# A change to a kernel

A Trainium2 kernel in raw Bass. Each change is traced through the code before it is run; then its result is given, and at the end why.

## The inputs

From the reference program:

~~~python
kernel_name = 'mk_adj_resnorm_d2_adj_r2_fd17ea'
_drawn_inputs = setup_inputs
def setup_inputs(seed: int=0):
    np.random.seed(seed)
    _w = jnp.asarray
    def _rec_inputs():
        import jax
        import jax.numpy as jnp
        _gk = jax.random.key(seed)
        x = -0.000125 + 0.9999 * jax.random.normal(jax.random.fold_in(_gk, 1), (8, 1024, 256), jnp.float32)
        _a = jax.random.bernoulli(jax.random.fold_in(_gk, 2), 0.00390625, (1024, 1024))
        _af = _a.astype(jnp.float32)
        adj = _af
        return (x, adj)
    x, adj = _rec_inputs()
    def _L0_gnn_setup():
        import jax, jax.numpy as jnp
        import numpy as np
        ALPHA = 0.2
        key = jax.random.key(seed)
        k0, k1, k2, k3 = jax.random.split(key, 4)
        B, N, C, F = (64, 512, 256, 256)
        x = jax.random.normal(k0, (B, N, C), dtype=jnp.float32)
        W = jax.random.normal(k1, (C, F), dtype=jnp.float32) * (1.414 / np.sqrt(C + F))
        a = jax.random.normal(k2, (2 * F, 1), dtype=jnp.float32) * (1.414 / np.sqrt(2 * F + 1))
        beta = jnp.ones((1,), dtype=jnp.float32)
        mask = (jax.random.uniform(k3, (N, N)) < 0.3).astype(jnp.float32)
        return {'x': x, 'W': W, 'a': a, 'beta': beta, 'mask': mask}
    _L0_gnn_all = _L0_gnn_setup()
    _L0_gnn_in = {k: v for k, v in _L0_gnn_all.items() if k in ('W', 'a', 'beta')}
    del _L0_gnn_all
    def _L1_gnn_setup():
        import jax, jax.numpy as jnp
        import numpy as np
        B, N, F_IN, F_OUT = (16, 1024, 256, 256)
        key = jax.random.key(seed)
        k1, k2, k3 = jax.random.split(key, 3)
        x = jax.random.normal(k1, (B, N, F_IN), dtype=jnp.float32)
        adj = jax.random.uniform(k2, (N, N), dtype=jnp.float32)
        bound = np.sqrt(6.0 / F_OUT)
        weight = jax.random.uniform(k3, (F_IN, F_OUT), dtype=jnp.float32, minval=-bound, maxval=bound)
        bias = jnp.zeros((F_OUT,), dtype=jnp.float32)
        return {'x': x, 'adj': adj, 'weight': weight, 'bias': bias}
    _L1_gnn_all = _L1_gnn_setup()
    _L1_gnn_in = {k: v for k, v in _L1_gnn_all.items() if k in ('weight', 'bias')}
    del _L1_gnn_all
    return {'x': x, 'adj': adj, 'L0_gnn_W': _L0_gnn_in['W'], 'L0_gnn_a': _L0_gnn_in['a'], 'L0_gnn_beta': _L0_gnn_in['beta'], 'L1_gnn_weight': _L1_gnn_in['weight'], 'L1_gnn_bias': _L1_gnn_in['bias']}
def setup_inputs(seed=0):
    import zlib
    import numpy as np
    out = dict(_drawn_inputs(seed))
    spreads = {'L1_gnn_bias': (0.0, 0.1)}
    factors = {'L0_gnn_a': 6.23}
    for name, (base, spread) in spreads.items():
        noise = np.random.default_rng([zlib.crc32(name.encode()), seed]).standard_normal(out[name].shape)
        drawn = base * np.exp(spread * noise) if base else spread * noise
        out[name] = jnp.asarray(drawn.astype(out[name].dtype))
    for name, factor in factors.items():
        out[name] = (out[name] * factor).astype(out[name].dtype)
    return out
~~~

## The kernel

This version passes the check below. Parts that the changes do not touch are left out, as marked.

~~~python
from contextlib import ExitStack
import concourse.bass as bass
import concourse.mybir as mybir
F32 = mybir.dt.float32
F32R = mybir.dt.float32r
ALU = mybir.AluOpType
ACT = mybir.ActivationFunctionType
AXX = mybir.AxisListType.X
P = 128
B, N, D = 8, 1024, 256
T = N // P
C = D // P
NT = B * T
PAIRS = T // 2
HALF = T // 2 * P
SLOPE = 0.2
EPS = 1e-5
TINY = 1.2e-38
ZR = 2
SR = 2
XS = 2 * T
def build(nc, x, xT, adj, adjT, W0, a, beta, W1, bias, out):
    with ExitStack() as ctx:
        def sb(name, shape, dt=F32):
            return ctx.enter_context(nc.sbuf_tensor(name, shape, dt))
        def pb(name):
            return ctx.enter_context(nc.psum_tensor(name, [P, 512], F32))
        def sem(name):
            return ctx.enter_context(nc.semaphore(name))
        def rings(columns):
            return [columns[:, i, :] for i in range(columns.shape[1])]
# ... lines 32 to 38 left out
        ident = sb("ident", [P, P])
# ... lines 40 to 45 left out
        neg_half = sb("neg_half", [P, T // 2])
        neg_one = sb("neg_one", [P, 2])
# ... lines 48 to 52 left out
        xT_sb = sb("xT_sb", [P, 2, C, 2 * P])
        xs_hi = sb("xs_hi", [P, C, 2 * P], F32R)
        xs_lo = sb("xs_lo", [P, C, 2 * P], F32R)
# ... lines 56 to 60 left out
        prob = sb("prob", [P, N])
# ... lines 62 to 66 left out
        o_var_eps, o_rstd, o_mean_rstd, o_shift = rings(sb("o_per_row", [P, 4, 2]))
        stats = sb("stats", [P, SR, 6])
        mv = sb("mv", [P, SR, 2])
        x1 = sb("x1", [P, XS, D])
        x1s_hi = sb("x1s_hi", [P, 2, D], F32R)
        x1s_lo = sb("x1s_lo", [P, 2, D], F32R)
        gt_hi = sb("gt_hi", [P, 2, C, HALF], F32R)
        gt_lo = sb("gt_lo", [P, 2, C, HALF], F32R)
        o_stats = sb("o_stats", [P, 2, 6])
        o_mv = sb("o_mv", [P, 2, 2])
        v12 = sb("v12", [P, C, 2])
# ... lines 78 to 82 left out
        bank_pt = [pb("bank_pt0"), pb("bank_pt1")]
        bank_att = pb("bank_att")
        bank_mix = pb("bank_mix")
        bank_acc = [pb(f"bank_acc{i}") for i in range(4)]
        x_in = [sem(f"x_in{s}") for s in range(XS // 2)]
        out_done = [sem(f"out_done{s}") for s in range(XS // 2)]
        xT_in = [sem(f"xT_in{q}") for q in range(2)]
# ... lines 90 to 94 left out
        v_done, w0_rounded, w1_rounded, w_split = sem("v_done"), sem("w0_rounded"), sem("w1_rounded"), sem("w_split")
        beta_done = sem("beta_done")
        adjT_rounded, adjT_split, adjT_checked = sem("adjT_rounded"), sem("adjT_split"), sem("adjT_checked")
# ... lines 98 to 101 left out
        x_rounded, x_split = sem("x_rounded"), sem("x_split")
        h_done, h_rounded, h_split = sem("h_done"), sem("h_rounded"), sem("h_split")
# ... lines 104 to 106 left out
        exp_done, prob_ready = sem("exp_done"), sem("prob_ready")
        pt_done, pt_rounded, pt_split = sem("pt_done"), sem("pt_rounded"), sem("pt_split")
        att_done, eu_done, em_done, elu_done = sem("att_done"), sem("eu_done"), sem("em_done"), sem("elu_done")
# ... lines 110 to 112 left out
        omean_rstd_done, oshift_done = sem("omean_rstd_done"), sem("oshift_done")
        x1s_done = sem("x1s_done")
        x1s_rounded, x1s_split, x1s_used = sem("x1s_rounded"), sem("x1s_split"), sem("x1s_used")
        gt_rounded, gt_split, product_done = sem("gt_rounded"), sem("gt_split"), sem("product_done")
        acc_done, r2_done, ostats_done, omv_done, ove_done, orstd_done, result_ready = (
            sem("acc_done"), sem("r2_done"), sem("ostats_done"), sem("omv_done"), sem("ove_done"),
            sem("orstd_done"), sem("result_ready"))
        def wait(eng, signal, count):
            if not isinstance(count, int) or count > 0:
                eng.wait_ge(signal, count)
        def live(b, t, shift=0):
            return not isinstance(b, int) or 0 <= T * b + t + shift < NT
        def batch_live(b):
            return not isinstance(b, int) or 0 <= b < B
        def steps(eng, step):
            for g in range(-T // 2, T):
                step(g // T, g // T // 2, g // T % 2, g % T)
            with eng.Fori(0, (B - 2) // 2) as i:
                for b, half, u in ((i * 2 + 1, i, 1), (i * 2 + 2, i + 1, 0)):
                    for t in range(T):
                        step(b, half, u, t)
            for b in (B - 1, B):
                for t in range(T):
                    step(b, b // 2, b % 2, t)
        def x0_part(buffer, q):
            return buffer[:, q // 2, :, q % 2 * 2 * P:(q % 2 + 1) * 2 * P]
        def deg_group(b, t):
            return {-1: 0, 2: 1}.get(T * b + t) if isinstance(b, int) else None
        def slot(u, t, shift=0):
            return (T * u + t + shift) % XS
        def adjT_step(b, t):
            k = T * b + t + 1 if isinstance(b, int) else -1
            return k if 0 <= k < T else None
        def deg_steps(b, t):
            g = T * b + t if isinstance(b, int) else T
            return (0, 1) if g == -T // 2 else (g + T // 2 + 1,) if -T // 2 < g < T // 2 - 1 else ()
# ... lines 149 to 151 left out
            def load_xT(b, q):
                m = b * PAIRS + q
                wait(sp, h_done, m - 1)
                sp.dma_start(xT_sb[:, q % 2, :, :], xT[m]).then_inc(xT_in[q % 2], 16)
            def load_x(b, u, q):
                s = slot(u, 2 * q)
                sp.dma_start(x1[:, s:s + 2, :], x[b * PAIRS + q]).then_inc(x_in[s // 2], 16)
# ... lines 159 to 210 left out
        def _(pool):
            pool.memset(neg_half[:, :], -0.5).then_inc(omean_rstd_done, 1)
            pool.memset(neg_one[:, :], -1.0).then_inc(result_ready, 1)
            pool.memset(ones[:, :], 1.0)
            pool.memset(ident[:, :], 0.0).then_inc(const_done, 1)
            pool.wait_ge(const_done, 1)
            pool.affine_select(out=ident[:, :], in_=ident[:, :], compare_op=ALU.not_equal, fill=1.0, base=0,
                               pattern=[[-1, P]], channel_multiplier=1).then_inc(const_done, 1)
            pool.wait_ge(const_done, 2)
            def rest_of_x(b, q):
                pool.wait_ge(x_rounded, b * PAIRS + q + 1)
                pool.tensor_tensor(xs_lo[:, :, :], xT_sb[:, q % 2, :, :], xs_hi[:, :, :].bitcast(F32),
                                   ALU.subtract).then_inc(x_split, 1)
            def step(b, half, u, t):
                n = b * T + t
                if batch_live(b + 1) and t == 0:
                    rest_of_x(b + 1, 0)
                if live(b, t, -2):
                    k, s = (t - 2) % T, slot(u, t, -2)
                    wait(pool, x1s_used, n - 3)
                    if isinstance(b, int) and n in (2, 6):
                        pool.wait_ge(dis_ready, n // 4 + 1)
                    pool.wait_ge(x1_ready, n - 1)
                    if live(b, t, -1):
                        pool.wait_ge(r_done, n)
                    pool.tensor_tensor(elu[:, :], x1[:, s, :], dis[:, k:k + 1].to_broadcast([P, D]),
                                       ALU.mult).then_inc(x1s_done, 1)
                    pool.wait_ge(x1s_rounded, n - 1)
                    pool.wait_ge(x1s_done, n - 1)
                    pool.tensor_tensor(x1s_lo[:, t % 2, :], elu[:, :], x1s_hi[:, t % 2, :].bitcast(F32),
                                       ALU.subtract).then_inc(x1s_split, 1)
                if batch_live(b - 1) and t >= 4:
                    m = (b - 1) * PAIRS + t - 3
                    pool.wait_ge(result_ready, m)
                    pool.wait_ge(ove_done, m)
                    pool.tensor_tensor(o_rstd[:, :], o_var_eps[:, :], neg_half[:, 0:2], ALU.pow).then_inc(orstd_done, 1)
                    pool.wait_ge(orstd_done, m)
                    pool.tensor_tensor(o_mean_rstd[:, :], o_mv[:, :, 0], o_rstd[:, :],
                                       ALU.mult).then_inc(omean_rstd_done, 1)
                    pool.wait_ge(omean_rstd_done, m + 1)
                    pool.tensor_tensor(o_shift[:, :], o_mean_rstd[:, :], neg_one[:, :], ALU.mult).then_inc(oshift_done, 1)
                if live(b, t, -1):
                    k = (t - 1) % SR
                    one = slice(k, k + 1)
                    pool.wait_ge(ve_done, n)
                    pool.tensor_tensor(rstd[:, one], var_eps[:, one], neg_half[:, 0:1], ALU.pow).then_inc(rstd_done, 1)
                    pool.wait_ge(rstd_done, n)
                    pool.tensor_tensor(mean_rstd[:, one], mv[:, k, 0:1], rstd[:, one],
                                       ALU.mult).then_inc(mean_rstd_done, 1)
                    pool.wait_ge(mean_rstd_done, n)
                    pool.tensor_tensor(shift[:, one], mean_rstd[:, one], neg_one[:, 0:1],
                                       ALU.mult).then_inc(shift_done, 1)
                if live(b, t, -2):
                    s = slot(u, t, -2)
                    if isinstance(b, int) and n == 2:
                        pool.wait_ge(bias_in, 16)
                    pool.wait_ge(x1s_split, n - 1)
                    pool.tensor_tensor(x1[:, s, :], x1[:, s, :], bias_bc[:, :], ALU.add).then_inc(x1b_done, 1)
                if live(b, t):
                    s = slot(u, t)
                    pool.wait_ge(x_in[s // 2], (half + 1) * 16)
                    pool.wait_ge(elu_done, n + 1)
                    pool.tensor_tensor(x1[:, s, :], x1[:, s, :], elu[:, :], ALU.add).then_inc(r_done, 1)
                if batch_live(b + 1) and t < 3:
                    rest_of_x(b + 1, t + 1)
                i = deg_group(b, t)
                if i is not None:
                    cols = slice(4 * i, 4 * i + 4)
                    pool.wait_ge(deg_clamped, i + 1)
                    pool.tensor_tensor(dis[:, cols], deg[:, cols], neg_half[:, :], ALU.pow).then_inc(deg_rooted, 1)
            steps(pool, step)
        @block.scalar
        def _(act):
            act.wait_ge(w0_in, 16)
            nc.scalar.activation(w0_hi[:, :, :], w0_raw, ACT.Copy).then_inc(w0_rounded, 1)
            def round_h(b, par, q):
                act.wait_ge(h_done, b * PAIRS + q + 1)
                nc.scalar.activation(h_hi[:, par, 2 * q:2 * q + 2, :], bank_mix[:, :].rearrange(
                    "p (j d) -> p j d", j=2), ACT.Copy).then_inc(h_rounded, 1)
            def normalize_out(b, u, q):
                act.wait_ge(oshift_done, b * PAIRS + q + 1)
                for i in range(2):
                    s = slot(u, 2 * q + i)
                    last = nc.scalar.activation(x1[:, s, :], x1[:, s, :], ACT.Identity,
                                                scale=o_rstd[:, i:i + 1], bias=o_shift[:, i:i + 1])
                last.then_inc(result_ready, 1)
            def round_gt(b, i):
                if i == 0:
                    act.wait_ge(acc_done, b + 1)
                else:
                    act.wait_ge(x1s_used, b * T + T)
                for c in range(C):
                    nc.scalar.activation(gt_hi[:, i, c, :], bank_acc[2 * i + c][:, :], ACT.Copy).then_inc(gt_rounded, 1)
            def copy_s2(b, i):
                if i == 0:
                    wait(act, z_ready, b * T)
                act.wait_ge(s2row_done, b * 2 + i + 1)
                nc.scalar.activation(s2b[:, i * HALF:(i + 1) * HALF], bank_mix[:, :], ACT.Copy).then_inc(s2b_ready, 1)
            for q in range(PAIRS):
                act.wait_ge(h_done, q + 1)
                nc.scalar.activation(h_hi[:, 0, 2 * q:2 * q + 2, :], bank_acc[q][:, :].rearrange(
                    "p (j d) -> p j d", j=2), ACT.Copy).then_inc(h_rounded, 1)
            act.wait_ge(w1_in, 16)
            nc.scalar.activation(w1_hi[:, :, :], w1_raw, ACT.Copy).then_inc(w1_rounded, 1)
            def step(b, half, u, t):
                n = b * T + t
                if batch_live(b + 1) and t == 5:
                    copy_s2(b + 1, 0)
                if live(b, t, -2):
                    k, s = (t - 2) % T, slot(u, t, -2)
                    if isinstance(b, int) and n in (2, 6):
                        act.wait_ge(dis_ready, n // 4 + 1)
                    wait(act, x1s_used, n - 3)
                    act.wait_ge(x1_ready, n - 1)
                    nc.scalar.activation(x1s_hi[:, t % 2, :], x1[:, s, :], ACT.Copy,
# ... lines 326 to 328 left out
                if live(b, t, 1):
                    k = (t + 1) % SR
                    wait(act, pt_done, n * 2 + 2)
                    act.wait_ge(negmax_done, n + 2)
                    nc.scalar.activation(prob[:, :], score[:, k % ZR, :], ACT.Exp,
                                         bias=neg_max[:, k:k + 1],
                                         accum_out=row_sum[:, k:k + 1]).then_inc(exp_done, 1)
                if batch_live(b + 1) and t < 4:
                    round_h(b + 1, 1 - u, t)
                if batch_live(b + 1) and t == 5:
                    copy_s2(b + 1, 1)
                if live(b, t):
                    act.wait_ge(att_done, n + 1)
                    wait(act, r_done, n)
                    if live(b, t, -2):
                        act.wait_ge(x1s_split, n - 1)
                    nc.scalar.activation(elu[:, :], bank_att[:, 0:D], ACT.Exp,
                                         scale=inv_sum[:, t % SR:t % SR + 1]).then_inc(eu_done, 1)
                if batch_live(b - 1) and t == 2:
                    round_gt(b - 1, 1)
                if live(b, t, 1):
                    for i in range(2):
                        act.wait_ge(pt_done, n * 2 + 3 + i)
                        nc.scalar.activation(pt_hi[:, 4 * i:4 * i + 4, :], bank_pt[i][:, :].rearrange(
                            "p (k q) -> p k q", k=4), ACT.Copy).then_inc(pt_rounded, 1)
                if live(b, t, -1):
# ... lines 355 to 360 left out
                if live(b, t, 3):
# ... lines 362 to 364 left out
                        act.wait_ge(s2b_ready, b * 2 + 4)
                    if isinstance(b, int) and n == -2:
                        act.wait_ge(w_split, 2)
                    wait(act, exp_done, n + 2)
                    nc.scalar.activation(score[:, (t + 3) % ZR, :], s2b[:, :], ACT.Identity,
                                         bias=s12[:, par, tz, 0:1]).then_inc(z_ready, 1)
                k = adjT_step(b, t)
                if k is not None:
                    act.wait_ge(adjT_split, k + 1)
                    nc.scalar.activation(adjT_raw[k % 2], adjT_lo[:, k, :].bitcast(F32), ACT.Abs,
                                         accum_out=rest_sum[:, k:k + 1]).then_inc(adjT_checked, 1)
            steps(act, step)
        @block.vector
        def _(dve):
# ... lines 379 to 387 left out
            dve.wait_ge(w0_rounded, 1)
            dve.tensor_tensor(w0_lo[:, :, :], w0_raw, w0_hi[:, :, :].bitcast(F32), ALU.subtract).then_inc(w_split, 1)
            def split_x(b, q):
                m = b * PAIRS + q
                dve.wait_ge(xT_in[q % 2], (b * 2 + q // 2 + 1) * 16)
                if isinstance(b, int) and b == 0:
                    dve.tensor_copy(x0_part(gt_hi, q), xT_sb[:, q % 2, :, :]).then_inc(x_rounded, 1)
                    dve.wait_ge(x_rounded, m + 1)
                    dve.tensor_tensor(x0_part(gt_lo, q), xT_sb[:, q % 2, :, :],
                                      x0_part(gt_hi, q).bitcast(F32), ALU.subtract).then_inc(x_split, 1)
                else:
                    dve.wait_ge(h_done, m)
                    dve.tensor_copy(xs_hi[:, :, :], xT_sb[:, q % 2, :, :]).then_inc(x_rounded, 1)
            def rest_of_h(b, par, q, bank):
                dve.wait_ge(h_rounded, b * PAIRS + q + 1)
                dve.tensor_tensor(h_lo[:, par, 2 * q:2 * q + 2, :], bank[:, :].rearrange("p (j d) -> p j d", j=2),
                                  h_hi[:, par, 2 * q:2 * q + 2, :].bitcast(F32), ALU.subtract).then_inc(h_split, 1)
            def rest_of_gt(b, i):
                for c in range(C):
                    dve.wait_ge(gt_rounded, b * 4 + 2 * i + c + 1)
                    dve.tensor_tensor(gt_lo[:, i, c, :], bank_acc[2 * i + c][:, :], gt_hi[:, i, c, :].bitcast(F32),
                                      ALU.subtract).then_inc(gt_split, 1)
            def residual(b, u, q):
                if q == 0:
                    dve.wait_ge(x1b_done, b * T + T)
                dve.wait_ge(product_done, b * PAIRS + q + 1)
                for j in range(2):
                    m = 2 * q + j
                    s = slot(u, m)
                    dve.scalar_tensor_tensor(out=x1[:, s, :], in0=bank_mix[:, j * D:(j + 1) * D],
                                             scalar=dis[:, m:m + 1], in1=x1[:, s, :], op0=ALU.mult,
                                             op1=ALU.add).then_inc(r2_done, 1)
            def step(b, half, u, t):
                n = b * T + t
                out_pair = batch_live(b - 1) and 3 <= t < 7
                if batch_live(b + 1) and t == 0:
                    split_x(b + 1, 0)
                if batch_live(b - 1) and t == 2:
                    rest_of_gt(b - 1, 0)
                if live(b, t, -1):
                    dve.wait_ge(stats_done, n)
                if live(b, t, 2):
                    k = (t + 2) % ZR
                    dve.wait_ge(z_ready, n + 3)
                    dve.scalar_tensor_tensor(out=score[:, k, :], in0=score[:, k, :], scalar=SLOPE,
                                             in1=score[:, k, :], op0=ALU.mult, op1=ALU.max).then_inc(leaky_done, 1)
                if live(b, t, -1):
                    k = (t - 1) % SR
                    dve.bn_aggr(mv[:, k, :], stats[:, k, :]).then_inc(mv_done, 1)
                    if live(b, t, 2):
                        dve.wait_ge(leaky_done, n + 3)
                    dve.wait_ge(mv_done, n)
                    dve.tensor_scalar(var_eps[:, k:k + 1], mv[:, k, 1:2], EPS, None, ALU.add).then_inc(ve_done, 1)
                if live(b, t, 1):
                    k, m = (t + 1) % SR, (t + 1) % T
# ... lines 443 to 446 left out
                    dve.scalar_tensor_tensor(out=prob[:, m * P:(m + 1) * P], in0=beta_ident[:, :],
                                             scalar=row_sum[:, k:k + 1], in1=prob[:, m * P:(m + 1) * P],
                                             op0=ALU.mult, op1=ALU.add).then_inc(prob_ready, 1)
                if live(b, t, 2):
                    k = (t + 2) % SR
# ... lines 452 to 459 left out
                if live(b, t):
                    dve.wait_ge(eu_done, n + 1)
                    dve.tensor_scalar(elu[:, :], elu[:, :], 1.0, -1.0,
                                      ALU.min, ALU.add).then_inc(em_done, 1)
                if batch_live(b + 1) and live(b, t) and t < 4:
                    dve.tensor_copy(s12[:, 1 - u, 2 * t:2 * t + 2, :],
                                    bank_att[:, D:D + 4].rearrange("p (j v) -> p j v", v=2)).then_inc(s_ready, 1)
                if live(b, t, 2):
                    k = (t + 2) % SR
                    dve.wait_ge(max_done, n + 3)
                    dve.tensor_scalar(neg_max[:, k:k + 1], row_max[:, k:k + 1], -1.0, None,
                                      ALU.mult).then_inc(negmax_done, 1)
                if live(b, t):
                    e = elu[:, :]
                    dve.wait_ge(em_done, n + 1)
                    dve.scalar_tensor_tensor(out=e, in0=bank_att[:, 0:D], scalar=inv_sum[:, t % SR:t % SR + 1],
                                             in1=e, op0=ALU.mult, op1=ALU.max).then_inc(elu_done, 1)
                if batch_live(b + 1) and t < 4:
                    rest_of_h(b + 1, 1 - u, t, bank_mix)
                if live(b, t, 1):
                    for i in range(2):
                        dve.wait_ge(pt_rounded, n * 2 + 3 + i)
                        dve.tensor_tensor(pt_lo[:, 4 * i:4 * i + 4, :], bank_pt[i][:, :].rearrange(
                            "p (k q) -> p k q", k=4), pt_hi[:, 4 * i:4 * i + 4, :].bitcast(F32),
                            ALU.subtract).then_inc(pt_split, 1)
                if batch_live(b + 1) and t < 3:
                    split_x(b + 1, t + 1)
                if out_pair:
                    q = t - 3
                    residual(b - 1, 1 - u, q)
                    for i in range(2):
                        s = slot(1 - u, 2 * q + i)
                        dve.wait_ge(r2_done, b * T - T + 2 * q + i + 1)
                        dve.bn_stats(o_stats[:, i, :], x1[:, s, :]).then_inc(ostats_done, 1)
                    dve.wait_ge(omean_rstd_done, b * PAIRS - PAIRS + q + 1)
                    dve.wait_ge(ostats_done, b * T - T + 2 * q + 2)
                if live(b, t):
                    k = t % SR
                    dve.wait_ge(r_done, n + 1)
                    dve.bn_stats(stats[:, k, :], x1[:, slot(u, t), :]).then_inc(stats_done, 1)
                if out_pair:
                    for i in range(2):
                        dve.bn_aggr(o_mv[:, i, :], o_stats[:, i, :]).then_inc(omv_done, 1)
                    dve.wait_ge(omv_done, b * T - T + 2 * (t - 3) + 2)
                    dve.tensor_scalar(o_var_eps[:, :], o_mv[:, :, 1], EPS, None, ALU.add).then_inc(ove_done, 1)
                if batch_live(b - 1) and t == 2:
                    rest_of_gt(b - 1, 1)
                k = adjT_step(b, t)
                if k is not None:
                    dve.wait_ge(adjT_in[k % 2], 16 * (k // 2 + 1))
                    dve.tensor_copy(adjT_hi[:, k, :], adjT_raw[k % 2]).then_inc(adjT_rounded, 1)
                    dve.wait_ge(adjT_rounded, k + 1)
                    dve.tensor_tensor(adjT_lo[:, k, :], adjT_raw[k % 2], adjT_hi[:, k, :].bitcast(F32),
                                      ALU.subtract).then_inc(adjT_split, 1)
                for m in deg_steps(b, t):
                    dve.wait_ge(adj_in[m], 16)
                    dve.reduce_sum(deg[:, m:m + 1], adj_sb[:, m, :], AXX).then_inc(deg_done, 1)
                i = deg_group(b, t)
                if i is not None:
                    cols = slice(4 * i, 4 * i + 4)
                    dve.wait_ge(deg_done, 4 * i + 4)
                    dve.tensor_scalar(deg_pos[:, cols], deg[:, cols], 0.0, None, ALU.is_gt)
                    dve.tensor_scalar(deg[:, cols], deg[:, cols], TINY, None, ALU.max).then_inc(deg_clamped, 1)
                i = deg_group(b, t - 1)
                if i is not None:
# ... lines 525 to 534 left out
            for q in range(PAIRS):
                split_x(0, q)
                if q:
                    rest_of_h(0, 0, q - 1, bank_acc[q - 1])
            dve.wait_ge(h_done, PAIRS)
            dve.tensor_copy(s12[:, 0, :, :], bank_mix[:, 0:2 * T].rearrange("p (j v) -> p j v", v=2)).then_inc(s_ready, PAIRS)
            rest_of_h(0, 0, PAIRS - 1, bank_acc[PAIRS - 1])
            dve.wait_ge(w1_rounded, 1)
            dve.tensor_tensor(w1_lo[:, :, :], w1_raw, w1_hi[:, :, :].bitcast(F32), ALU.subtract).then_inc(w_split, 1)
            dve.wait_ge(const_done, 2)
            dve.wait_ge(beta_in, 16)
            dve.tensor_scalar(beta_ident[:, :], ident[:, :], beta_bc[:, :], None, ALU.mult).then_inc(beta_done, 1)
            steps(dve, step)
        @block.tensor
        def _(pe):
            def product(bank, lhs, rhs, pieces, first=True, last=True, skip=False):
                passes = [(l, r, p) for p in pieces for l, r in ((0, 0), (0, 1), (1, 0))]
                for j, (l, r, p) in enumerate(passes):
                    mm = pe.matmul(bank, lhs[l](p), rhs[r](p), start=first and j == 0,
                                   stop=last and j == len(passes) - 1, skip_group_check=skip)
                return mm
            def make_h(b, q, parts, bank, bank_s, s_at, s_first):
                pe.wait_ge(x_split, b * PAIRS + q + 1)
                for j in range(2):
                    cols = slice(j * P, (j + 1) * P)
                    at = s_at + 2 * j
                    for c in range(C):
                        pe.matmul(bank_s[:, at:at + 2], xT_sb[:, q % 2, c, cols], v12[:, c, :],
                                  start=s_first and c == 0, stop=c == C - 1, skip_group_check=not s_first)
                for j in range(2):
                    cols = slice(j * P, (j + 1) * P)
                    x_parts = [lambda c, s=s: s[:, c, cols] for s in parts]
                    mm = product(bank[:, j * D:(j + 1) * D], x_parts,
                                 [lambda c, w=w: w[:, c, :] for w in (w0_hi, w0_lo)], range(C))
                mm.then_inc(h_done, 1)
            def s2_rows(b, par, i):
                if i == 0:
                    pe.wait_ge(s_ready, b * PAIRS + PAIRS)
                for j in range(4):
                    mm = pe.transpose(bank_mix[:, j * P:(j + 1) * P],
                                      s12[:, par, 4 * i + j, 1:2].to_broadcast([P, P]), ident[:, :])
                mm.then_inc(s2row_done, 1)
            def attend(u, i):
                return product(bank_att[:, 0:D], [lambda k, p=p: p[:, k, :] for p in (pt_hi, pt_lo)],
                               [lambda k, h=h: h[:, u, k, 0:D] for h in (h_hi, h_lo)],
                               range(4 * i, 4 * i + 4), first=i == 0, last=i == 1)
            def accumulate(par, k, i, need_rest_value):
                def one_pass(l, r, first=False, last=False):
                    for c in range(C):
                        mm = pe.matmul(bank_acc[2 * i + c][:, :], l[:, par, c * P:(c + 1) * P],
                                       r[:, k, i * HALF:(i + 1) * HALF], start=first and k == 0,
                                       stop=last and k == T - 1)
                    return mm
                one_pass(x1s_hi, adjT_hi, first=True)
                if need_rest_value is None:
                    one_pass(x1s_hi, adjT_lo)
                else:
                    with pe.If(need_rest_value != 0):
                        one_pass(x1s_hi, adjT_lo)
                mm = one_pass(x1s_lo, adjT_hi, last=True)
                return mm
            def times_w1(q):
                for j in range(2):
                    cols = slice((q % 2 * 2 + j) * P, (q % 2 * 2 + j + 1) * P)
                    mm = product(bank_mix[:, j * D:(j + 1) * D],
                                 [lambda c, g=g: g[:, q // 2, c, cols] for g in (gt_hi, gt_lo)],
                                 [lambda c, w=w: w[:, c, :] for w in (w1_hi, w1_lo)], range(C))
                mm.then_inc(product_done, 1)
            pe.wait_ge(v_done, 1)
            pe.wait_ge(w_split, 1)
            for q in range(PAIRS):
                make_h(0, q, [x0_part(g, q) for g in (gt_hi, gt_lo)], bank_acc[q], bank_mix, 4 * q, True)
            pe.wait_ge(const_done, 2)
            loaded = []
            def rest_flag(b):
                return None if isinstance(b, int) and b < 1 else loaded[0]
            def step(b, half, u, t):
                n = b * T + t
                if live(b, t, -3):
                    k = (t - 3) % T
                    if k == 0:
                        wait(pe, gt_split, b * 4)
                    accumulate((t - 1) % 2, k, 1, rest_flag(b)).then_inc(x1s_used, 1)
                if batch_live(b + 1) and t == 5:
                    if isinstance(b, int) and b == 0:
                        pe.wait_ge(h_split, 2 * PAIRS)
                    wait(pe, r2_done, b * T - T + 4)
                    s2_rows(b + 1, 1 - u, 0)
                if live(b, t):
                    if t == 0:
                        pe.wait_ge(h_split, b * PAIRS + PAIRS)
                    wait(pe, elu_done, n)
                    pe.wait_ge(pt_split, n * 2 + 1)
                    attend(u, 0)
                if batch_live(b + 1) and t < 4:
                    if t > 0:
                        pe.wait_ge(h_split, b * PAIRS + PAIRS + t)
                    make_h(b + 1, t, [xs_hi, xs_lo], bank_mix, bank_att, D, False)
                if batch_live(b + 1) and t == 5:
                    pe.wait_ge(s2b_ready, b * 2 + 3)
                    s2_rows(b + 1, 1 - u, 1)
                if live(b, t):
                    pe.wait_ge(pt_split, n * 2 + 2)
                    attend(u, 1).then_inc(att_done, 1)
                if batch_live(b - 1) and 3 <= t < 7:
                    q = t - 3
                    if batch_live(b + 1) and t == 3:
                        pe.wait_ge(h_split, b * PAIRS + 2 * PAIRS)
                    elif batch_live(b + 1) and t == 5:
                        pe.wait_ge(s2b_ready, b * 2 + 4)
                    elif t > 3:
                        pe.wait_ge(r2_done, b * T - T + 2 * q)
                    if q % 2 == 0:
                        pe.wait_ge(gt_split, b * 4 - 2 + q)
                    times_w1(q)
                if live(b, t, 1):
                    pe.wait_ge(prob_ready, n + 2)
                    for i in range(2):
                        for j in range(4):
                            k = 4 * i + j
                            mm = pe.transpose(bank_pt[i][:, j * P:(j + 1) * P], prob[:, k * P:(k + 1) * P],
                                              ident[:, :])
                        mm.then_inc(pt_done, 1)
                if live(b, t, -2):
                    k = (t - 2) % T
                    if isinstance(b, int) and n - 2 < T:
                        pe.wait_ge(adjT_split, k + 1)
                    if k == 0:
                        wait(pe, gt_split, b * 4 - 2)
                    pe.wait_ge(x1s_split, n - 1)
                    mm = accumulate(t % 2, k, 0, rest_flag(b))
                    if k == T - 1:
                        mm.then_inc(acc_done, 1)
                if isinstance(b, int) and n == T - 1:
                    pe.wait_ge(rest_any_done, 1)
                    pe.wait_ge(s2b_ready, 4)
                    pe.matmul(bank_mix[0:1, 0:T], ones[:, :], rest_any[:, :], start=True,
                              stop=True).then_inc(rest_count_done, 1)
                    pe.wait_ge(need_rest_ready, 1)
                    loaded.append(pe.value_load(need_rest[0:1, 0:1], min_val=0, max_val=1))
            steps(pe, step)
def kernel(x, adj, L0_gnn_W, L0_gnn_a, L0_gnn_beta, L1_gnn_weight, L1_gnn_bias):
# ... lines 677 to 695 left out
    args = [nc.dram_tensor(name, v.shape, mybir.dt.from_np(v.dtype), kind="ExternalInput").ap()
            for name, v in arrays.items()]
    out = nc.dram_tensor("out_d", (pairs, P, 2, D), F32, kind="ExternalOutput").ap()
# ... lines 699 to 702 left out
~~~

## The check

Each version is built for the chip and then run in the instruction-level simulator with its race detector on. The run must end, and the outputs must be finite and agree with the reference within bounds. A version can fail by a data race, a semaphore race, a deadlock, NaN or inf, wrong values, a read of memory that it has not written, or a refusal by the build. The simulator fills memory that was never written with NaN and refuses most reads of bytes that still belong to an earlier tile.

## Change 1, to the kernel above

~~~diff
--- before.py
+++ after.py
@@ -223,8 +223,8 @@
                                    ALU.subtract).then_inc(x_split, 1)
             def step(b, half, u, t):
                 n = b * T + t
-                if batch_live(b + 1) and t == 0:
-                    rest_of_x(b + 1, 0)
+                if batch_live(b + 1) and t < 4:
+                    rest_of_x(b + 1, t)
                 if live(b, t, -2):
                     k, s = (t - 2) % T, slot(u, t, -2)
                     wait(pool, x1s_used, n - 3)
@@ -239,16 +239,6 @@
                     pool.wait_ge(x1s_done, n - 1)
                     pool.tensor_tensor(x1s_lo[:, t % 2, :], elu[:, :], x1s_hi[:, t % 2, :].bitcast(F32),
                                        ALU.subtract).then_inc(x1s_split, 1)
-                if batch_live(b - 1) and t >= 4:
-                    m = (b - 1) * PAIRS + t - 3
-                    pool.wait_ge(result_ready, m)
-                    pool.wait_ge(ove_done, m)
-                    pool.tensor_tensor(o_rstd[:, :], o_var_eps[:, :], neg_half[:, 0:2], ALU.pow).then_inc(orstd_done, 1)
-                    pool.wait_ge(orstd_done, m)
-                    pool.tensor_tensor(o_mean_rstd[:, :], o_mv[:, :, 0], o_rstd[:, :],
-                                       ALU.mult).then_inc(omean_rstd_done, 1)
-                    pool.wait_ge(omean_rstd_done, m + 1)
-                    pool.tensor_tensor(o_shift[:, :], o_mean_rstd[:, :], neg_one[:, :], ALU.mult).then_inc(oshift_done, 1)
                 if live(b, t, -1):
                     k = (t - 1) % SR
                     one = slice(k, k + 1)
@@ -260,6 +250,16 @@
                     pool.wait_ge(mean_rstd_done, n)
                     pool.tensor_tensor(shift[:, one], mean_rstd[:, one], neg_one[:, 0:1],
                                        ALU.mult).then_inc(shift_done, 1)
+                if batch_live(b - 1) and t >= 4:
+                    m = (b - 1) * PAIRS + t - 3
+                    pool.wait_ge(result_ready, m)
+                    pool.wait_ge(ove_done, m)
+                    pool.tensor_tensor(o_rstd[:, :], o_var_eps[:, :], neg_half[:, 0:2], ALU.pow).then_inc(orstd_done, 1)
+                    pool.wait_ge(orstd_done, m)
+                    pool.tensor_tensor(o_mean_rstd[:, :], o_mv[:, :, 0], o_rstd[:, :],
+                                       ALU.mult).then_inc(omean_rstd_done, 1)
+                    pool.wait_ge(omean_rstd_done, m + 1)
+                    pool.tensor_tensor(o_shift[:, :], o_mean_rstd[:, :], neg_one[:, :], ALU.mult).then_inc(oshift_done, 1)
                 if live(b, t, -2):
                     s = slot(u, t, -2)
                     if isinstance(b, int) and n == 2:
@@ -271,8 +271,6 @@
                     pool.wait_ge(x_in[s // 2], (half + 1) * 16)
                     pool.wait_ge(elu_done, n + 1)
                     pool.tensor_tensor(x1[:, s, :], x1[:, s, :], elu[:, :], ALU.add).then_inc(r_done, 1)
-                if batch_live(b + 1) and t < 3:
-                    rest_of_x(b + 1, t + 1)
                 i = deg_group(b, t)
                 if i is not None:
                     cols = slice(4 * i, 4 * i + 4)
@@ -314,8 +312,6 @@
             nc.scalar.activation(w1_hi[:, :, :], w1_raw, ACT.Copy).then_inc(w1_rounded, 1)
             def step(b, half, u, t):
                 n = b * T + t
-                if batch_live(b + 1) and t == 5:
-                    copy_s2(b + 1, 0)
                 if live(b, t, -2):
                     k, s = (t - 2) % T, slot(u, t, -2)
                     if isinstance(b, int) and n in (2, 6):
@@ -333,10 +329,8 @@
                     nc.scalar.activation(prob[:, :], score[:, k % ZR, :], ACT.Exp,
                                          bias=neg_max[:, k:k + 1],
                                          accum_out=row_sum[:, k:k + 1]).then_inc(exp_done, 1)
-                if batch_live(b + 1) and t < 4:
-                    round_h(b + 1, 1 - u, t)
                 if batch_live(b + 1) and t == 5:
-                    copy_s2(b + 1, 1)
+                    copy_s2(b + 1, 0)
                 if live(b, t):
                     act.wait_ge(att_done, n + 1)
                     wait(act, r_done, n)
@@ -344,8 +338,10 @@
                         act.wait_ge(x1s_split, n - 1)
                     nc.scalar.activation(elu[:, :], bank_att[:, 0:D], ACT.Exp,
                                          scale=inv_sum[:, t % SR:t % SR + 1]).then_inc(eu_done, 1)
-                if batch_live(b - 1) and t == 2:
-                    round_gt(b - 1, 1)
+                if batch_live(b + 1) and t < 4:
+                    round_h(b + 1, 1 - u, t)
+                if batch_live(b + 1) and t == 5:
+                    copy_s2(b + 1, 1)
                 if live(b, t, 1):
                     for i in range(2):
                         act.wait_ge(pt_done, n * 2 + 3 + i)
@@ -368,6 +364,8 @@
                     wait(act, exp_done, n + 2)
                     nc.scalar.activation(score[:, (t + 3) % ZR, :], s2b[:, :], ACT.Identity,
                                          bias=s12[:, par, tz, 0:1]).then_inc(z_ready, 1)
+                if batch_live(b - 1) and t == 2:
+                    round_gt(b - 1, 1)
                 k = adjT_step(b, t)
                 if k is not None:
                     act.wait_ge(adjT_split, k + 1)
@@ -419,11 +417,22 @@
                                              op1=ALU.add).then_inc(r2_done, 1)
             def step(b, half, u, t):
                 n = b * T + t
-                out_pair = batch_live(b - 1) and 3 <= t < 7
+                out_pair = batch_live(b - 1) and t >= 4
                 if batch_live(b + 1) and t == 0:
                     split_x(b + 1, 0)
                 if batch_live(b - 1) and t == 2:
                     rest_of_gt(b - 1, 0)
+                if batch_live(b - 1) and t == 3:
+                    rest_of_gt(b - 1, 1)
+                if out_pair:
+                    q = t - 4
+                    residual(b - 1, 1 - u, q)
+                    for i in range(2):
+                        s = slot(1 - u, 2 * q + i)
+                        dve.wait_ge(r2_done, b * T - T + 2 * q + i + 1)
+                        dve.bn_stats(o_stats[:, i, :], x1[:, s, :]).then_inc(ostats_done, 1)
+                    dve.wait_ge(omean_rstd_done, b * PAIRS - PAIRS + q + 1)
+                    dve.wait_ge(ostats_done, b * T - T + 2 * q + 2)
                 if live(b, t, -1):
                     dve.wait_ge(stats_done, n)
                 if live(b, t, 2):
@@ -431,6 +440,11 @@
                     dve.wait_ge(z_ready, n + 3)
                     dve.scalar_tensor_tensor(out=score[:, k, :], in0=score[:, k, :], scalar=SLOPE,
                                              in1=score[:, k, :], op0=ALU.mult, op1=ALU.max).then_inc(leaky_done, 1)
+                if out_pair:
+                    for i in range(2):
+                        dve.bn_aggr(o_mv[:, i, :], o_stats[:, i, :]).then_inc(omv_done, 1)
+                    dve.wait_ge(omv_done, b * T - T + 2 * q + 2)
+                    dve.tensor_scalar(o_var_eps[:, :], o_mv[:, :, 1], EPS, None, ALU.add).then_inc(ove_done, 1)
                 if live(b, t, -1):
                     k = (t - 1) % SR
                     dve.bn_aggr(mv[:, k, :], stats[:, k, :]).then_inc(mv_done, 1)
@@ -474,36 +488,20 @@
                     dve.wait_ge(em_done, n + 1)
                     dve.scalar_tensor_tensor(out=e, in0=bank_att[:, 0:D], scalar=inv_sum[:, t % SR:t % SR + 1],
                                              in1=e, op0=ALU.mult, op1=ALU.max).then_inc(elu_done, 1)
-                if batch_live(b + 1) and t < 4:
-                    rest_of_h(b + 1, 1 - u, t, bank_mix)
                 if live(b, t, 1):
                     for i in range(2):
                         dve.wait_ge(pt_rounded, n * 2 + 3 + i)
                         dve.tensor_tensor(pt_lo[:, 4 * i:4 * i + 4, :], bank_pt[i][:, :].rearrange(
                             "p (k q) -> p k q", k=4), pt_hi[:, 4 * i:4 * i + 4, :].bitcast(F32),
                             ALU.subtract).then_inc(pt_split, 1)
+                if batch_live(b + 1) and t < 4:
+                    rest_of_h(b + 1, 1 - u, t, bank_mix)
                 if batch_live(b + 1) and t < 3:
                     split_x(b + 1, t + 1)
-                if out_pair:
-                    q = t - 3
-                    residual(b - 1, 1 - u, q)
-                    for i in range(2):
-                        s = slot(1 - u, 2 * q + i)
-                        dve.wait_ge(r2_done, b * T - T + 2 * q + i + 1)
-                        dve.bn_stats(o_stats[:, i, :], x1[:, s, :]).then_inc(ostats_done, 1)
-                    dve.wait_ge(omean_rstd_done, b * PAIRS - PAIRS + q + 1)
-                    dve.wait_ge(ostats_done, b * T - T + 2 * q + 2)
                 if live(b, t):
                     k = t % SR
                     dve.wait_ge(r_done, n + 1)
                     dve.bn_stats(stats[:, k, :], x1[:, slot(u, t), :]).then_inc(stats_done, 1)
-                if out_pair:
-                    for i in range(2):
-                        dve.bn_aggr(o_mv[:, i, :], o_stats[:, i, :]).then_inc(omv_done, 1)
-                    dve.wait_ge(omv_done, b * T - T + 2 * (t - 3) + 2)
-                    dve.tensor_scalar(o_var_eps[:, :], o_mv[:, :, 1], EPS, None, ALU.add).then_inc(ove_done, 1)
-                if batch_live(b - 1) and t == 2:
-                    rest_of_gt(b - 1, 1)
                 k = adjT_step(b, t)
                 if k is not None:
                     dve.wait_ge(adjT_in[k % 2], 16 * (k // 2 + 1))
@@ -553,14 +551,15 @@
                     mm = pe.matmul(bank, lhs[l](p), rhs[r](p), start=first and j == 0,
                                    stop=last and j == len(passes) - 1, skip_group_check=skip)
                 return mm
-            def make_h(b, q, parts, bank, bank_s, s_at, s_first):
+            def make_s(b, q, bank, at, first):
+                pe.wait_ge(xT_in[q % 2], (b * 2 + q // 2 + 1) * 16)
+                for j in range(2):
+                    for c in range(C):
+                        pe.matmul(bank[:, at + 2 * j:at + 2 * j + 2], xT_sb[:, q % 2, c, j * P:(j + 1) * P],
+                                  v12[:, c, :], start=first and c == 0, stop=c == C - 1,
+                                  skip_group_check=not first)
+            def make_h(b, q, parts, bank):
                 pe.wait_ge(x_split, b * PAIRS + q + 1)
-                for j in range(2):
-                    cols = slice(j * P, (j + 1) * P)
-                    at = s_at + 2 * j
-                    for c in range(C):
-                        pe.matmul(bank_s[:, at:at + 2], xT_sb[:, q % 2, c, cols], v12[:, c, :],
-                                  start=s_first and c == 0, stop=c == C - 1, skip_group_check=not s_first)
                 for j in range(2):
                     cols = slice(j * P, (j + 1) * P)
                     x_parts = [lambda c, s=s: s[:, c, cols] for s in parts]
@@ -601,41 +600,63 @@
                                  [lambda c, w=w: w[:, c, :] for w in (w1_hi, w1_lo)], range(C))
                 mm.then_inc(product_done, 1)
             pe.wait_ge(v_done, 1)
-            pe.wait_ge(w_split, 1)
             for q in range(PAIRS):
-                make_h(0, q, [x0_part(g, q) for g in (gt_hi, gt_lo)], bank_acc[q], bank_mix, 4 * q, True)
+                make_s(0, q, bank_mix, 4 * q, True)
+                if q == 0:
+                    pe.wait_ge(w_split, 1)
+                make_h(0, q, [x0_part(g, q) for g in (gt_hi, gt_lo)], bank_acc[q])
             pe.wait_ge(const_done, 2)
             loaded = []
             def rest_flag(b):
                 return None if isinstance(b, int) and b < 1 else loaded[0]
             def step(b, half, u, t):
                 n = b * T + t
-                if live(b, t, -3):
-                    k = (t - 3) % T
-                    if k == 0:
-                        wait(pe, gt_split, b * 4)
-                    accumulate((t - 1) % 2, k, 1, rest_flag(b)).then_inc(x1s_used, 1)
+                if live(b, t):
+                    if t == 0:
+                        pe.wait_ge(h_split, b * PAIRS + PAIRS)
+                    wait(pe, elu_done, n)
+                    pe.wait_ge(pt_split, n * 2 + 1)
+                    attend(u, 0)
+                    if batch_live(b + 1) and t < 4:
+                        make_s(b + 1, t, bank_att, D, False)
                 if batch_live(b + 1) and t == 5:
                     if isinstance(b, int) and b == 0:
                         pe.wait_ge(h_split, 2 * PAIRS)
                     wait(pe, r2_done, b * T - T + 4)
                     s2_rows(b + 1, 1 - u, 0)
                 if live(b, t):
-                    if t == 0:
-                        pe.wait_ge(h_split, b * PAIRS + PAIRS)
-                    wait(pe, elu_done, n)
-                    pe.wait_ge(pt_split, n * 2 + 1)
-                    attend(u, 0)
+                    pe.wait_ge(pt_split, n * 2 + 2)
+                    attend(u, 1).then_inc(att_done, 1)
                 if batch_live(b + 1) and t < 4:
                     if t > 0:
                         pe.wait_ge(h_split, b * PAIRS + PAIRS + t)
-                    make_h(b + 1, t, [xs_hi, xs_lo], bank_mix, bank_att, D, False)
+                    make_h(b + 1, t, [xs_hi, xs_lo], bank_mix)
                 if batch_live(b + 1) and t == 5:
                     pe.wait_ge(s2b_ready, b * 2 + 3)
                     s2_rows(b + 1, 1 - u, 1)
-                if live(b, t):
-                    pe.wait_ge(pt_split, n * 2 + 2)
-                    attend(u, 1).then_inc(att_done, 1)
+                if live(b, t, 1):
+                    pe.wait_ge(prob_ready, n + 2)
+                    for i in range(2):
+                        for j in range(4):
+                            k = 4 * i + j
+                            mm = pe.transpose(bank_pt[i][:, j * P:(j + 1) * P], prob[:, k * P:(k + 1) * P],
+                                              ident[:, :])
+                        mm.then_inc(pt_done, 1)
+                if live(b, t, -3):
+                    k = (t - 3) % T
+                    if k == 0:
+                        wait(pe, gt_split, b * 4)
+                    accumulate((t - 1) % 2, k, 1, rest_flag(b)).then_inc(x1s_used, 1)
+                if live(b, t, -2):
+                    k = (t - 2) % T
+                    if isinstance(b, int) and n - 2 < T:
+                        pe.wait_ge(adjT_split, k + 1)
+                    if k == 0:
+                        wait(pe, gt_split, b * 4 - 2)
+                    pe.wait_ge(x1s_split, n - 1)
+                    mm = accumulate(t % 2, k, 0, rest_flag(b))
+                    if k == T - 1:
+                        mm.then_inc(acc_done, 1)
                 if batch_live(b - 1) and 3 <= t < 7:
                     q = t - 3
                     if batch_live(b + 1) and t == 3:
@@ -647,24 +668,6 @@
                     if q % 2 == 0:
                         pe.wait_ge(gt_split, b * 4 - 2 + q)
                     times_w1(q)
-                if live(b, t, 1):
-                    pe.wait_ge(prob_ready, n + 2)
-                    for i in range(2):
-                        for j in range(4):
-                            k = 4 * i + j
-                            mm = pe.transpose(bank_pt[i][:, j * P:(j + 1) * P], prob[:, k * P:(k + 1) * P],
-                                              ident[:, :])
-                        mm.then_inc(pt_done, 1)
-                if live(b, t, -2):
-                    k = (t - 2) % T
-                    if isinstance(b, int) and n - 2 < T:
-                        pe.wait_ge(adjT_split, k + 1)
-                    if k == 0:
-                        wait(pe, gt_split, b * 4 - 2)
-                    pe.wait_ge(x1s_split, n - 1)
-                    mm = accumulate(t % 2, k, 0, rest_flag(b))
-                    if k == T - 1:
-                        mm.then_inc(acc_done, 1)
                 if isinstance(b, int) and n == T - 1:
                     pe.wait_ge(rest_any_done, 1)
                     pe.wait_ge(s2b_ready, 4)
~~~

### Trace

1. The diff, hunk by hunk.
 - Pool: `rest_of_x(b + 1, t)` now runs at the top of t = 0..3 (before: q = 0 at the top, the rest at the end of t-1). Touches `xs_lo`, `x_split`.
 - Pool: the `o_rstd`/`o_mean_rstd`/`o_shift` chain moves behind the `rstd` chain; same waits.
 - ACT: `copy_s2(…,0)` moves behind the `prob` Exp; `round_h` and `copy_s2(…,1)` move behind the `elu` Exp (`bank_mix`, `s2b`, `h_hi`); `round_gt(b-1,1)` moves near the end of t = 2.
 - DVE: `out_pair` goes from t = 3..6 to t = 4..7, at the top of the step; `rest_of_gt(b-1,1)` goes from the end of t = 2 to the top of t = 3; `rest_of_h` goes behind `pt_lo`.
 - PE: `make_s` is split off with its own `xT_in` wait; `attend` comes first, `make_h` follows `attend(u, 1)`, then transposes, accumulations and `times_w1`. The `w_split` wait in the setup moves behind `make_s(0, 0)`.

2. Pool, `rest_of_x`. It waits `x_rounded >= (b+1)*4+t+1`. For t = 1 the producer is `split_x(b+1,1)` late in DVE step 0, which waits `h_done >= (b+1)*4+1`, the `make_h(b+1,0)` of PE step 0. That `make_h` needs `x_split` from the top of Pool step 0, fed by DVE's `split_x(b+1,0)` at t = 0. No cycle. The old `xs_lo` readers are finished, since `x_rounded` was issued only after that `h_done`.

3. `make_s` reads `xT_sb` without waiting for `x_split`. Can the bytes be missing or overwritten? `pe.wait_ge(xT_in[q % 2], (b * 2 + q // 2 + 1) * 16)` is the count `split_x` uses. For b = 2, q = 3: m = 11, buffer 1, sixth load, 96 = (4+1+1)*16. The next load into a buffer waits `h_done >= m-1`, so load m+2 waits for count m+1, which is `make_h` of m. `make_s` of m precedes that `make_h` on PE, and the Trainium skill's TensorE page states that matmuls complete in program order. Only one load per semaphore is in flight, so the threshold has one meaning.

4. `make_s` with `first=False` writes `bank_att[:, 256:260]` with no start. `attend(u, 0)` starts a group just before it; the skill's PSUM page says this clears the written bits of the whole bank on those quadrants, leaving data. The c = 0 matmul therefore overwrites and c = 1 adds. `attend(u, 1)` has no start and disturbs nothing. Old `s12` reads: PE waits `elu_done >= n`, whose instruction follows the earlier `s12` copy in DVE's strict FIFO. The new copy runs after `eu_done`, hence after `att_done` and `make_s`.

5. Setup: `make_s(0,0)` needs `v12`, covered by `v_done`; `make_h(0,0)` still follows `w_split >= 1`. The bank columns 4q..4q+3 are disjoint, and each pair of matmuls finishes before the next start.

6. `bank_mix` at b = 2. t = 0..2: `make_h(3,t)`, each later one behind `h_split` 12+t. t = 3: `make_h`, then `times_w1(0)` behind `h_split >= 16`. t = 4: `times_w1(1)` waits `r2_done >= 10`, given by `residual(1,·,0)` at the top of DVE step 4. t = 5: `s2_rows(…,0)` waits `r2_done >= 12`, now from the top of DVE step 5, whose product came from PE step 4. `s2_rows(…,1)` waits `s2b_ready >= 7`, `times_w1(2)` waits 8, and t = 6 waits `r2_done >= 14`. All four readers are covered.

7. The last residual now runs at DVE t = 7, and `make_h(b+1,0)` of the next step has no `r2_done` wait. Does it overwrite `bank_mix` too early? It waits `x_split`, from Pool after `x_rounded`, from DVE's `split_x` in the next step. DVE itself passed `dve.wait_ge(r2_done, …)` for both halves of q = 3 in t = 7 before that. The chain orders it. For b = 7 and 8 no `make_h` runs; `times_w1(0)` at t = 3 waits `gt_split >= b*4-2`, issued at DVE t = 2, again after that self-wait.

8. `s2` path at b = -1, t = 5: `r2_done` count is negative and skipped; `s_ready >= 4` orders the initial `s12` copy. PE waits `s2b_ready >= 1`; ACT runs copy 0, then copy 1, with no live `prob` or `elu` work (n = -3). In a middle trip ACT waits `pt_done >= 2n+2` (PE step n-1) and `negmax_done >= n+2` before copy 0, then needs `att_done` before copy 1. PE issues `attend(u, 1)` before `s2_rows(…,1)`, so neither blocks the other.

9. `gt` at b = 2. ACT's `round_gt(1,1)` waits `x1s_used >= 16`, the k = 7 accumulation in PE step t = 2. Nothing before it on PE needs ACT's later `round_gt`. DVE takes `gt_rounded` 7 and 8 at the top of t = 3; PE waits `gt_split >= 8` only before accumulation k = 0 of t = 3, behind attend and transposes. Banks 2 and 3 are not restarted before that. The place of `round_gt(b-1,0)` is left out; its `acc_done >= b` comes at the end of PE t = 1, while DVE's first reader is at t = 2.

10. Delayed accumulations and `x1s`. At n = 20 PE reads index 1 for token 17 and index 0 for token 18. ACT and Pool at n = 21 write index 1 after `x1s_used >= 18`, which is token 17's increment. Token 18's readers hold index 0 until n = 22 waits 19. Closed by `wait(act, x1s_used, n - 3)` and Pool's twin.

11. Prob and transposes: step n writes `bank_pt` for n+1 after `attend(u, 1)` waited `pt_split >= 2n+2`, so both old halves were read. `pt_hi` is rewritten after `pt_done`, which follows `attend` in PE order. ACT's `round_h` before `pt_hi` needs `make_h`, ahead of the transposes on PE. DVE reads `pt_lo` first and `rest_of_h` second; PE needs that `h_split` only after its transposes.

12. Output statistics at b = 2. q = 0 waits `omean_rstd_done >= 5`: one memset plus four of batch 0. q = 1 at t = 5 waits 6, from Pool t = 4. `ove_done` 5 is issued early in DVE t = 4, and Pool waits for it behind `ve_done`, also in DVE step 4. `q` is set in the first `out_pair` block and not rebound before `omv_done >= 8+2*q+2`. `o_var_eps` and `o_mv` are overwritten only after the mean product, which followed the `pow`. The slot of `normalize_out` is left out (partly left out: step); Pool's `result_ready >= m` asks only for the previous pair, as before, and DVE's block needs nothing of ACT's same step: `z_ready >= n+3` is from step n-1.

13. Tail: b = 8 accumulates t = 0..2, rounds at t = 2, splits at t = 3, multiplies t = 3..6 and adds residuals t = 4..7. PE's flag matmul at n = 7 waits `s2b_ready >= 4`, and at b = 0 no `times_w1` uses the bank. Loop trips b = 1..6 use the same symbolic counts. No buffer is added and operands keep their engines and memories.

14. Weighing: no cycle, uncovered overwrite or wrong count follows from the printed lines. The riskiest access is `make_h(b+1,0)` overwriting `bank_mix` after the residual moved to t = 7; DVE's own `r2_done` wait followed by `x_rounded` and `x_split` closes it. The left-out ACT and SP lines are the remaining risk. The forecast is a pass.

Verdict before the run: it passes the check (chance of passing: 86 in 100).

### Result

The version passed the check.

## Why change 1 passed

A near version failed with a data race:

~~~text
PsumBankConflict: PSUM bank conflict (core 0): PE WRITE(bank_att) and the earlier Activation READ(bank_att) both use PSUM bank 2, partitions 0-31, and nothing orders them: the earlier instruction is Activation instruction #17 and engine PE is only synchronized with Activation instructions through #13.
Prior Instruction I-1241 : ACT Activation wait:S[att_done]>=1 out=[dt.float32@elu_set:[[256, 128], [1, 256]]] in=[dt.float32@bank_att_set:[[512, 128], [1, 256]], 0, dt.float32@per_row_set+6:[[16, 128], [1, 1]], 0] func=ActivationFunctionType.Exp  update:S[eu_done]++1
[cut]
~~~

From that version to this one (the hunks that bear on the fault; one other is left out):

~~~diff
--- before.py
+++ after.py
@@ -552,12 +552,13 @@
                                    stop=last and j == len(passes) - 1, skip_group_check=skip)
                 return mm
-            def make_h(b, q, parts, bank, bank_s, s_at, s_first):
+            def make_s(b, q, bank, at, first):
+                pe.wait_ge(xT_in[q % 2], (b * 2 + q // 2 + 1) * 16)
+                for j in range(2):
+                    for c in range(C):
+                        pe.matmul(bank[:, at + 2 * j:at + 2 * j + 2], xT_sb[:, q % 2, c, j * P:(j + 1) * P],
+                                  v12[:, c, :], start=first and c == 0, stop=c == C - 1,
+                                  skip_group_check=not first)
+            def make_h(b, q, parts, bank):
                 pe.wait_ge(x_split, b * PAIRS + q + 1)
-                for j in range(2):
-                    cols = slice(j * P, (j + 1) * P)
-                    at = s_at + 2 * j
-                    for c in range(C):
-                        pe.matmul(bank_s[:, at:at + 2], xT_sb[:, q % 2, c, cols], v12[:, c, :],
-                                  start=s_first and c == 0, stop=c == C - 1, skip_group_check=not s_first)
                 for j in range(2):
                     cols = slice(j * P, (j + 1) * P)
@@ -615,4 +618,6 @@
                     pe.wait_ge(pt_split, n * 2 + 1)
                     attend(u, 0)
+                    if batch_live(b + 1) and t < 4:
+                        make_s(b + 1, t, bank_att, D, False)
                 if batch_live(b + 1) and t == 5:
                     if isinstance(b, int) and b == 0:
@@ -626,5 +631,5 @@
                     if t > 0:
                         pe.wait_ge(h_split, b * PAIRS + PAIRS + t)
-                    make_h(b + 1, t, [xs_hi, xs_lo], bank_mix, bank_att, D, False)
+                    make_h(b + 1, t, [xs_hi, xs_lo], bank_mix)
                 if batch_live(b + 1) and t == 5:
                     pe.wait_ge(s2b_ready, b * 2 + 3)
~~~

The easiest place to break is `bank_att`, shared by the attention sum in columns 0 to 255 and four score columns from 256. ACT reads it for `elu` behind `att_done`, and DVE reads it again before `elu_done`. The new line `make_s(b + 1, t, bank_att, D, False)` stands between `attend(u, 0)` and `attend(u, 1).then_inc(att_done, 1)`. Matmuls complete in program order by the TensorE skill page, so the score writes are finished when `att_done` rises. In the next step `wait(pe, elu_done, n)` holds PE until both readers are through.

In the near version `make_h(b + 1, t, [xs_hi, xs_lo], bank_mix, bank_att, D, False)`, placed after `attend(u, 1)`, still wrote the scores. ACT instruction I-1241 had been released by `att_done`, and PE had no wait on it before those score writes. The message names bank 2 and partitions 0-31; that the PE write is the first score matmul is likely, since its id is cut. Disjoint columns do not help: the PSUM skill page forbids TensorE writing while ScalarE reads one bank and quadrant, and the message applies the same rule. The kernel before the change was protected because its whole `make_h` call stood before `attend(u, 1)`.

On a chip. No chip run of this version is shown, and a pass in the simulator leaves that open.

The trace in hindsight. No step's conclusion proved false, but step 11 says that DVE reads `pt_lo`, which the code has it write from `bank_pt`, and step 13 gives t = 3 for a split whose first half runs at t = 2. Step 4 comes nearest to the cause: it places `make_s` ahead of `att_done` and derives the `s12` order from that. It tests written bits and the DVE copy only, and never ACT's `elu` Exp on the same bank, the read that raced in the near version. Step 14 instead ranks `bank_mix` and `make_h(b+1,0)` as riskiest; that access is ordered as step 7 says. The counts in steps 3, 6, 9, 10 and 12 recompute as stated. Step 9 on `round_gt(b-1,0)` and step 12 on `normalize_out` rested partly on left-out ACT lines; the pass settles those doubts for the simulator.

To carry over. When matmuls are moved past the instruction that signals a PSUM bank ready, list every engine that this signal releases to read the bank, and treat disjoint columns of the same bank and quadrant as a conflict.
